# A change to a kernel

A Trainium2 kernel in raw Bass. Each change is traced through the code before it is run; then its result is given, and at the end why.

## The inputs

From the reference program:

~~~python
kernel_name = 'mk_hybrid_d1_jaxref_r4_8e6346'
~~~

The reference program's inputs, by name, type and shape:

~~~text
L0_attn_a_x: float32 [16, 512, 256]
L0_attn_a_time_maa_x: float32 [1, 1, 256]
L0_attn_a_time_maa_w: float32 [1, 1, 256]
L0_attn_a_time_maa_k: float32 [1, 1, 256]
L0_attn_a_time_maa_v: float32 [1, 1, 256]
L0_attn_a_time_maa_r: float32 [1, 1, 256]
L0_attn_a_maa_w1: float32 [256, 128]
L0_attn_a_maa_w2: float32 [4, 32, 256]
L0_attn_a_decay_w1: float32 [256, 64]
L0_attn_a_decay_w2: float32 [64, 256]
L0_attn_a_time_decay: float32 [1, 1, 256]
L0_attn_a_time_faaaa: float32 [1, 16, 1, 1, 16]
L0_attn_a_Wr: float32 [256, 256]
L0_attn_a_Wk: float32 [256, 256]
L0_attn_a_Wv: float32 [256, 256]
L0_attn_a_Wo: float32 [256, 256]
L0_attn_a_ln_g: float32 [256]
L0_attn_a_ln_b: float32 [256]
L0_attn_b_Wq: float32 [256, 256]
L0_attn_b_Wk: float32 [256, 256]
L0_attn_b_Wv: float32 [256, 256]
L0_attn_b_Wb: float32 [256, 8]
L0_attn_b_ln_w: float32 [256]
L0_attn_b_ln_b: float32 [256]
L0_ffn_router_weight: float32 [16, 256]
L0_ffn_e_bias: float32 [16]
L0_ffn_gate_w: float32 [16, 128, 256]
L0_ffn_up_w: float32 [16, 128, 256]
L0_ffn_down_w: float32 [16, 256, 128]
L0_ffn_sh_gate_w: float32 [256, 256]
L0_ffn_sh_up_w: float32 [256, 256]
L0_ffn_sh_down_w: float32 [256, 256]
~~~

## The kernel

This version passes the check below. Parts that the changes do not touch are left out, as marked.

~~~python
import concourse.bass as bass
from concourse import mybir
from contextlib import ExitStack
B, T, C = 16, 512, 256
P = 128
NT = T // P
NH = C // P
E, EH = 16, 128
NS = 2
NE = NS + E
RH, RN, RQ = 16, 16, 64
DH, DN, DQ = 8, 32, 32
EPS = 1e-5
BIG = 1e9
FULL = 2.0 ** 15
XS = FULL / C ** 0.5
ROUTE = 2.5
# ... lines 18 to 26 stand in the diff
        if e > 0:
            yield from (("d", e - 1, 0), ("d", e - 1, 1))
    yield from (("d", NE - 1, 0), ("d", NE - 1, 1))
def merged(stages, counts):
# ... lines 31 to 49 left out
            2, 4, 2, 0, 4, 0, 4, 2,
            2, 4, 2, 0, 4, 0, 4, 2, 4, 0, 0]
def stages_b():
# ... lines 53 to 68 stand in the diff
    for step in order:
        for named in stages:
            if step[0] in named:
                named[step[0]](*step[1:])
def hybrid_layers(nc, x, maa, maa_w1, maa_w2, decay_w1, decay_w2, time_decay, u_col, w_rkvo, ln_a,
# ... lines 74 to 79 left out
    with ctx:
        copies = [0]
        def sb(name, shape, dt=f32, stack=ctx):
            if stack is not ctx:
                name = f"{name}_{copies[0]}"
            return stack.enter_context(nc.sbuf_tensor(name, shape, dt))
        f16 = mybir.dt.float16
        WG, WU = (sb(n, [P, 2, NH, NE * EH], f16) for n in ("WG", "WU"))
        WD = sb("WD", [EH, 2, NE, C], f16)
# ... lines 89 to 100 left out
        WKV, WQB = sb("WKV", [P, NH, 2 * C]), sb("WQB", [P, NH, C + DH])
        LNB = sb("LNB", [P, 2, C])
        K32 = {k: sb("c_" + k, [P, n]) for k, n in CONST32.items() if k != "lane_eye"}
        K16 = {k: sb("c_" + k, [P, n], bf16) for k, n in CONST16.items()}
        XR, X1, X2, X3 = (sb(n, [P, NT, C]) for n in ("XR", "X1", "X2", "X3"))
# ... lines 106 to 112 stand in the diff
        MAT = sb("MAT", [P, DQ, DQ])
        DW2, TD = (MAT[0:64, 8 * k:8 * k + 8, :].rearrange("p a b -> p (a b)") for k in range(2))
        a_dram = nc.dram_tensor("a_scratch", (P, DQ, DQ), f32).ap()
        t_dram = nc.dram_tensor("t_scratch", (P, DQ, DQ), f32).ap()
        ident, identb = K32["ident"], K16["identb"]
        banks = [ctx.enter_context(nc.psum_tensor(f"bank{i}", [P, 512], f32)) for i in range(8)]
# ... lines 119 to 121 left out
        def sem(name):
            sems[name] = ctx.enter_context(nc.semaphore(name))
            return sems[name]
        loaded = sem("loaded")
        n_var, n_rstd = sem("norm_var"), sem("norm_rstd")
        d_chain, p_chain, a_chain = sem("dve_chain"), sem("pool_chain"), sem("act_chain")
# ... lines 128 to 135 stand in the diff
            "ffn_gate", "ffn_up", "ffn_spread", "ffn_tanh", "ffn_gate_read", "ffn_hidden", "ffn_down"))
        f_res, f_out = sem("ffn_result"), sem("ffn_stored")
        filled = sem("ring_filled")
        emptied = [sem(f"ring{i}_emptied") for i in range(3)]
        x_in = sem("x_loaded")
        r_xt, r_xx = sem("r_xt"), sem("r_xx")
        f_eq = sem("ffn_equals")
        r_mixin, r_m, r_half, r_mixed, r_proj = (sem(n) for n in ("r_mix_in", "r_tanh", "r_half_mixed", "r_mixed", "r_projected"))
        r_dt, r_we, r_dec, r_ws = (sem(n) for n in ("r_decay_tanh", "r_rate", "r_decays", "r_chunk_decay"))
        r_k, r_v, r_r, r_kt, r_prod, r_rx = (sem(n) for n in ("r_k", "r_v", "r_rT", "r_kT", "r_product", "r_spread"))
        r_wm, r_e, r_p, r_kw, r_s, r_kv = (sem(n) for n in ("r_rate_masked", "r_weights", "r_scores", "r_kw", "r_state", "r_kv"))
        r_yn, r_yt, r_used = (sem(n) for n in ("r_y_norm", "r_yT", "r_scores_used"))
        r_yv, r_yr = sem("r_y_var"), sem("r_y_rstd")
        r_wx = sem("r_rate_by_channel")
        d_xt, d_vb, d_kb, d_vbb = (sem(n) for n in ("d_xt", "d_values_silu", "d_keys_by_beta", "d_values_by_beta"))
        d_ov, d_or, d_kc = sem("d_out_var"), sem("d_out_rstd"), sem("d_k_copied")
        d_zero, d_kx = sem("d_spread_cleared"), sem("d_keys_spread")
        d_qk, d_sq, d_ss, d_rn, d_kh, d_pt, d_turn, d_exp, d_a, d_st = (sem(n) for n in (
# ... lines 154 to 161 stand in the diff
        def end_block():
            copies[0] += 1
            nc.sync.sem_clear(every_sem)
# ... lines 165 to 167 left out
            def link(ins):
                count[0] += 1
                ins.then_inc(chain, 1)
                eng.wait_ge(chain, count[0])
            return link
        with nc.Block() as block:
            staged = ExitStack()
            G32, U32 = (sb(n, [P, NH, NE * EH], f32, staged) for n in ("g32", "u32"))
            SQ = WD[:, :, :, :].rearrange("p s e n -> p (s e n)").bitcast(f32).rearrange("p (a n) -> p a n", a=NH)
            D32 = sb("d32", [EH, NE, C], f32, staged)
            ONE = sb("one", [P, 1], f32, staged)
# ... lines 179 to 184 left out
            def _(sp):
                sp.dma_start(G32[:, :, :], gate.rearrange("(a p) n -> p a n", p=P)).then_inc(w_in[0], 16)
# ... lines 187 to 205 left out
                at = 0
                for k, cols in CONST32.items():
                    dst = INV[:, :, :].rearrange("p a b -> p (a b)") if k == "lane_eye" else K32[k][:, :]
                    sp.dma_start(dst, c32[:, at:at + cols]).then_inc(loaded, 16)
                    at += cols
                    n += 16
                at = 0
                for k, cols in CONST16.items():
                    sp.dma_start(K16[k][:, :], c16[:, at:at + cols]).then_inc(loaded, 16)
# ... lines 215 to 221 left out
                sp.sem_inc(x_in, 1)
                for weights in w_in:
                    sp.wait_ge(weights, 16)
            @block.tensor
# ... lines 226 to 236 stand in the diff
                pe.transpose(banks[1][0:2 * NE, 0:P], NM[:, :], ident[:, :]).then_inc(w_norm, 1)
                pe.wait_ge(w_max, 1)
                pe.matmul(banks[2][:, 0:2 * NE], MB[:, :], ident[0:2 * NE, 0:2 * NE], start=True, stop=True)\
                  .then_inc(w_norm, 1)
                pe.wait_ge(w_turn, 2)
                pe.transpose(banks[3][0:1, 0:P], DM[:, :], ident[:, :]).then_inc(w_norm, 1)
                pe.wait_ge(w_max, 2)
                pe.matmul(banks[4][:, 0:1], DXB[:, :], ident[0:1, 0:1], start=True, stop=True).then_inc(w_norm, 1)
            @block.scalar
            def _(act):
                act.wait_ge(w_in[0], 16)
                act.activation(SQ[:, :, :], G32[:, :, :], ACT.Square).then_inc(w_sq, 1)
                act.wait_ge(w_in[1], 16)
# ... lines 250 to 259 stand in the diff
                act.copy(WD[:, 0, :, :], D32[:, :, :]).then_inc(w_hi, 1)
            @block.gpsimd
            def _(pool):
# ... lines 263 to 269 stand in the diff
                pool.wait_ge(p_chain, 2)
                pool.wait_ge(x_in, 1)
                pool.wait_ge(w_root, 1)
                for m in range(2):
                    last = pool.tensor_tensor(RN_[:, m * NE:m * NE + NE], N2[:, m * NE:m * NE + NE],
                                              K32["nhalf"][:, 0:NE], ALU.pow)
                last.then_inc(p_chain, 1)
                for n, (w16, w32) in enumerate(((WG[:, :, :, :], G32[:, :, :]), (WU[:, :, :, :], U32[:, :, :]))):
                    pool.wait_ge(w_hi, n + 1)
                    pool.tensor_tensor(w16[:, 1], w32, w16[:, 0], ALU.subtract).then_inc(w_lo, 1)
                    if n == 0:
                        pool.wait_ge(w_root, 2)
                        pool.tensor_tensor(DR[:, :], DB[:, :], K32["nhalf"][:, 0:1], ALU.pow).then_inc(p_chain, 1)
# ... lines 283 to 288 stand in the diff
                link(dve.tensor_reduce(DWM[64:65, :], TD[0:1, :].rearrange("p (h n) -> p h n", n=RN), AX.X, ALU.add))
                dve.tensor_scalar(DWM[0:64, :], DWM[0:64, :], 1.0 / RN, None, ALU.mult)
                dve.tensor_scalar(DWM[64:65, :], DWM[64:65, :], 1.0 / RN, None, ALU.mult)
                for a in range(NH):
                    dve.tensor_scalar(UB[:, a, :], K32["same16"][:, :], UC[:, a:a + 1], None, ALU.mult)
                dve.wait_ge(w_norm, 2)
                dve.tensor_scalar(N2[:, :], banks[0][:, 0:2 * NE], TINY, None, ALU.max).then_inc(w_root, 1)
                dve.wait_ge(w_root, 1)
                dve.wait_ge(p_chain, 3)
                dve.tensor_tensor(NM[:, :], N2[:, :], RN_[:, :], ALU.mult).then_inc(w_turn, 1)
                dve.wait_ge(w_turn, 1)
                link(dve.tensor_tensor(NN[:, 0:NE], NM[:, 0:NE], NM[:, NE:], ALU.mult))
                link(dve.tensor_tensor(RR[:, 0:NE], RN_[:, 0:NE], RN_[:, NE:], ALU.mult))
                dve.wait_ge(w_norm, 3)
                link(dve.tensor_reduce(MX[:, :], banks[1][0:2 * NE, 0:P], AX.X, ALU.max))
                dve.tensor_copy(MB[:, :], MX[:, :].to_broadcast([2 * NE, P])).then_inc(w_max, 1)
                dve.wait_ge(w_norm, 4)
                link(dve.tensor_scalar(MS[:, :], banks[2][:, 0:2 * NE], 1.0 / FULL, None, ALU.mult))
                link(dve.reciprocal(RS[:, :], MS[:, :]))
                g4, u4 = (w[:, :, :].rearrange("p a (e n) -> p a e n", n=EH) for w in (G32, U32))
                def scale(w4, m):
                    for a in range(NH):
# ... lines 311 to 321 stand in the diff
                dve.tensor_scalar(FH[:, :], FH[:, :], 0.5 * HS / (XS * XS), None, ALU.mult)
# ... lines 323 to 328 stand in the diff
                dve.tensor_copy(DXB[:, :], DX[0:1, :].to_broadcast([1, P])).then_inc(w_max, 1)
                dve.wait_ge(w_norm, 6)
# ... lines 331 to 337 stand in the diff
                dve.wait_ge(w_hi, 3)
                dve.tensor_tensor(WD[:, 1, :, :], D32[:, :, :], WD[:, 0, :, :], ALU.subtract).then_inc(w_lo, 1)
# ... lines 340 to 343 left out
        def measure(dve, link, src, tiles):
# ... lines 345 to 351 left out
            dve.tensor_scalar(ve[:, a:b, 0], mv[:, a:b, 1], EPS, None, ALU.add).then_inc(n_var, 1)
        def standardise(dve, link, src, dst, tiles, turn):
            a, b = tiles
            dve.wait_ge(n_rstd, turn)
# ... lines 356 to 362 left out
        def root(pool, tiles, turn):
            a, b = tiles
            pool.wait_ge(n_var, turn)
            pool.tensor_tensor(ve[:, a:b, 1], ve[:, a:b, 0], K32["nhalf"][:, 0:b - a], ALU.pow).then_inc(n_rstd, 1)
            pool.wait_ge(n_rstd, turn)
        class Ffn:
            def __init__(self, tag, src, dst, stack, spare=None, lo_on_pool=True):
                self.lo_on_pool = lo_on_pool
                def t(n, shape, dt=f32):
                    return sb(f"{tag}_{n}", shape, dt, stack)
# ... lines 373 to 376 left out
                self.lt = t("lt", [E, T])
                self.sc, self.scb, self.gs, self.rk, self.wt, self.cw = (
# ... lines 379 to 385 stand in the diff
                for a, bank in enumerate((YA, YB)):
                    for t in range(NT):
                        last = pe.transpose(bank[:, t * P:t * P + P], NF[:, t, a * P:a * P + P], ident[:, :])
# ... lines 389 to 455 left out
            def act_gate(self, act, e, a):
# ... lines 457 to 461 left out
                act.activation(self.th[:, :], GB[:, :], ACT.Tanh, scale=FG[:, e:e + 1]).then_inc(f_tanh, 1)
            def act_hi(self, act, e):
# ... lines 464 to 466 left out
                act.copy(self.hp[:, e % 2, 0, :], self.h[:, :]).then_inc(f_hi, 1)
# ... lines 468 to 471 left out
            def lo(self, eng, e):
# ... lines 473 to 485 left out
            def dve_ranks(self, dve, link, values, n, low, ranks_out):
                v = values.rearrange("p (t e) -> p t e", e=n)
                mine = v.unsqueeze(3).to_broadcast([P, NT, n, n])
                other = v.unsqueeze(2).to_broadcast([P, NT, n, n])
                gt, eq = self.gt[:, :, 0:n, 0:n], self.eq[:, :, 0:n, 0:n]
                dve.tensor_tensor(gt, other, mine, ALU.is_gt)
                link(dve.tensor_tensor(eq, other, mine, ALU.is_equal))
                lo = low.rearrange("p (a b) -> p a b", b=n).unsqueeze(1).to_broadcast([P, NT, n, n])
                link(dve.tensor_tensor(eq, eq, lo, ALU.mult))
                link(dve.tensor_tensor(gt, gt, eq, ALU.add))
                link(dve.tensor_reduce(ranks_out.rearrange("p (t e) -> p t e", e=n), gt, AX.X, ALU.add))
            def dve_rank_groups(self, dve, link):
# ... lines 498 to 500 left out
                sc4 = self.sc[:, :].rearrange("p (t e) -> p t e", e=E)
                link(dve.tensor_tensor(self.scb[:, :].rearrange("p (t e) -> p t e", e=E), sc4,
                                       EB[:, :].unsqueeze(1).to_broadcast([P, NT, E]), ALU.add))
                g4 = self.scb[:, :].rearrange("p (g e) -> p g e", e=4)
                dve.tensor_tensor(self.pair[:, :, 0:3], g4[:, :, 0:3], g4[:, :, 1:4], ALU.add)
# ... lines 506 to 517 stand in the diff
                link(dve.tensor_reduce(self.sum[:, 0:NT], cw4, AX.X, ALU.add))
                link(dve.tensor_scalar(self.sum[:, 0:NT], self.sum[:, 0:NT], 1e-20, None, ALU.add))
                link(dve.reciprocal(self.sum[:, NT:], self.sum[:, 0:NT]))
                link(dve.tensor_tensor(cw4, cw4, self.sum[:, NT:].unsqueeze(2).to_broadcast([P, NT, E]), ALU.mult))
# ... lines 522 to 526 left out
                dve.tensor_copy(C3[:, :, 2 * E:3 * E], cw4).then_inc(f_c3, 1)
# ... lines 528 to 549 left out
            def dve_out(self, dve):
                dve.wait_ge(f_dn, NE)
                for n, bank in enumerate((YA, YB)):
                    dve.scalar_tensor_tensor(self.dst[:, 2 * n:2 * n + 2, :], bank[:, :].rearrange("p (t c) -> p t c", c=C),
                                             FO[:, :], self.src[:, 2 * n:2 * n + 2, :], ALU.mult, ALU.add).then_inc(f_res, 1)
# ... lines 555 to 560 left out
        def rwkv_ffn(rwkv_to=X1, ffn_rows=(X3, X3), norm_row=True, stores=()):
# ... lines 562 to 566 left out
            with ExitStack() as stack:
                def t(n, shape, dt=f32):
                    return sb("a_" + n, shape, dt, stack)
                if rwkv:
# ... lines 571 to 579 left out
                    RX = t("rx", [P, NH, 8, P])
# ... lines 581 to 586 left out
                if ffn_on:
                    spare = [RX[:, a, :, :].rearrange("p h n -> p (h n)") for a in range(NH)] if rwkv else None
# ... lines 589 to 597 left out
                TURN = turns([name for step in ORDER_A for name in fills(step)])
                def bank(name):
                    return RING[TURN[name] % 3]
                def take(pe, name):
                    n = TURN[name]
                    if n >= 3:
                        pe.wait_ge(emptied[n % 3], n // 3)
                    return RING[n % 3]
                def wait_fill(eng, name):
                    eng.wait_ge(filled, TURN[name] + 1)
                    return bank(name)
                def empty(name):
                    return emptied[TURN[name] % 3]
                with nc.Block() as block:
# ... lines 612 to 620 left out
                    def _(pe):
# ... lines 622 to 669 left out
                        def decays():
# ... lines 671 to 675 left out
                            for i in range(NT):
                                for a in range(NH):
                                    rates = WX[:, i * C + a * P:i * C + a * P + P]
                                    at = 128 + a * 8 + 2 * i
# ... lines 680 to 695 left out
                        def scores(i):
                            pe.wait_ge(r_kt, 2)
                            pe.wait_ge(r_rx, 2 * i + 2)
                            for a in range(NH):
                                b = take(pe, ("score", i, a))
                                for c in range(2):
                                    at = i * P + c * RQ
# ... lines 703 to 705 left out
                        def carried(i, c):
                            b, at = bank(("y", i)), i * P + c * RQ
# ... lines 708 to 712 left out
                        def intra(i):
# ... lines 714 to 716 left out
                            for c in range(2):
                                rows = slice(c * RQ, c * RQ + RQ)
# ... lines 719 to 753 left out
                        stages = dict(mix_in=mix_in, mix_first=mix_first, mix=mix, use=use, decay_rates=decay_rates,
# ... lines 755 to 758 left out
                    def _(act):
# ... lines 760 to 821 left out
                        stages = dict(mix_in=mix_in, mix_first=mix_first, use=use, decay_rates=decay_rates, decays=decays,
# ... lines 823 to 825 left out
                    def _(dve):
# ... lines 827 to 909 left out
                        stages = dict(mix_in=mix_in, mix=mix, decay_rates=decay_rates, scores=scores,
# ... lines 911 to 914 left out
                    def _(pool):
# ... lines 916 to 923 left out
                        def spread(i):
# ... lines 925 to 932 left out
                        def decayed(i):
# ... lines 934 to 938 left out
                            for c in range(2):
                                rows = slice(c * RQ, c * RQ + RQ)
# ... lines 941 to 965 left out
                            pool.tensor_tensor(yve[:, i, 1:2], yve[:, i, 0:1], K32["nhalf"][:, 0:1], ALU.pow)\
# ... lines 967 to 972 left out
                        stages = dict(decays=decays, prep=prep, scores=scores, inter=inter, turn_y=turn_y,
# ... lines 974 to 977 left out
        def delta_ffn(delta_to=X3, ffn_rows=(X1, X2), load_row=None, store_row=None):
# ... lines 979 to 981 left out
            with ExitStack() as stack:
                def t(n, shape, dt=f32):
                    return sb("b_" + n, shape, dt, stack)
# ... lines 985 to 991 stand in the diff
                    TMP = QX[:, :, :, :].rearrange("p a h n -> p (a h n)").rearrange("p (c j) -> p c j", j=DQ)
                    AS = t("as", [P, 2, C])
                    PT = t("pT", [P, NT, DH, DQ])
                    TI = t("ti", [P, NT, DH, DQ])
                    S = t("s", [P, NH, P])
                    O = ND
                spare = [v.rearrange("p a b -> p (a b)") for v in
                         (MAT[:, :, :], TI[:, :, :, :].rearrange("p t h j -> p (t h) j"))] if delta else None
                ffn = Ffn("fb", *ffn_rows, stack, spare)
# ... lines 1001 to 1007 stand in the diff
                    n = TURN[name]
                    if n >= 3:
                        pe.wait_ge(emptied[n % 3], n // 3)
                    return RING[n % 3]
                def wait_fill(eng, name):
                    eng.wait_ge(filled, TURN[name] + 1)
                    return RING[TURN[name] % 3]
                def empty(name):
                    return emptied[TURN[name] % 3]
                def uses(k):
                    return len([n for n in TURN.values() if n % 3 == k])
                with nc.Block() as block:
                    @block.sync
                    def _(sp):
# ... lines 1022 to 1044 left out
                        for c in range(4):
                            for i in range(NT):
                                sp.dma_start(TI[32 * c:32 * c + 32, i, :, :], t_v[c][:, i, :, :]).then_inc(d_tld, 16)
                        sp.wait_ge(d_tld, 16 * 16)
                    @block.tensor
                    def _(pe):
                        def project_in():
                            for a in range(NH):
# ... lines 1053 to 1055 left out
                                last.then_inc(filled, 1)
                        def project(i):
# ... lines 1058 to 1061 left out
                            last.then_inc(filled, 1)
# ... lines 1063 to 1066 left out
                            last.then_inc(filled, 1)
                        def turn(i):
                            pe.wait_ge(d_kh, i + 1)
                            b = take(pe, ("t1", i))
                            for a in range(NH):
                                pe.transpose(b[:, a * P:a * P + P], Q[:, i, a * P:a * P + P], ident[:, :])
                                last = pe.transpose(b[:, C + a * P:C + a * P + P], KH[:, i, a * P:a * P + P], ident[:, :])
                            last.then_inc(filled, 1)
# ... lines 1075 to 1081 stand in the diff
                            pe.wait_ge(d_kx, 4 * i + 4)
                            pe.wait_ge(d_exp, i + 1)
                            b = take(pe, ("ap", i))
                            for c in range(4):
                                rows, toks = slice(32 * c, 32 * c + 32), slice(i * P + 32 * c, i * P + 32 * c + 32)
                                for a in range(NH):
                                    pe.matmul(b[rows, a * P:a * P + P], KBT[:, a, toks], KX[:, a, :, rows], start=True, stop=True)
                                    last = pe.matmul(b[rows, C + a * P:C + a * P + P], KHT[:, a, toks], QX[:, a, :, rows],
                                                     start=True, stop=True)
                            last.then_inc(filled, 1)
                        def key_state(g):
                            rows, toks = slice(32 * (g % 4), 32 * (g % 4) + 32), slice(g * 32, g * 32 + 32)
# ... lines 1094 to 1115 stand in the diff
                                pe.wait_ge(d_os, i)
                            for a in range(NH):
                                pe.matmul(outputs(g)[:, a * P:a * P + P], QT[:, a, g * 32:g * 32 + 32], S[:, a, :],
                                          start=a == 0, stop=False)
                        def values(g):
# ... lines 1121 to 1124 left out
                            if c == 3:
                                last.then_inc(d_o, 1)
                        def update(g):
                            i, c = g // 4, g % 4
                            pe.wait_ge(d_vs, g + 1)
                            if g < 15:
                                for a in range(NH):
                                    last = pe.matmul(SP[:, a * P:a * P + P], KH[:, i, a * P:a * P + P],
                                                     VP[:, c, a * P:a * P + P], start=g == 0 and a == 0,
                                                     stop=True, skip_group_check=True)
# ... lines 1135 to 1142 stand in the diff
                        link = linker(act, a_chain)
                        def project_in():
                            for a in range(NH):
                                b = wait_fill(act, f"x{a}")
                                act.copy(XT[:, a, :], b[:, :]).then_inc(d_xt, 1)
                                act.wait_ge(d_xt, a + 1)
                                act.sem_inc(empty(f"x{a}"), 1)
                        def project(i):
# ... lines 1151 to 1153 left out
                            act.activation(SQ[:, :], b[:, 0:C], ACT.Square).then_inc(d_sq, 1)
                            if i >= 2:
                                act.wait_ge(d_vbb, i - 1)
                            act.copy(KH[:, i, :], b[:, 0:C]).then_inc(d_kc, 1)
# ... lines 1158 to 1160 left out
                            act.copy(Q[:, i, :], b[:, 0:C]).then_inc(d_qk, 1)
                            act.wait_ge(d_qk, i + 1)
                            act.sem_inc(empty(("qb", i)), 1)
                        def turn(i):
                            b = wait_fill(act, ("t1", i))
                            toks = slice(i * P, i * P + P)
                            act.copy(QT[:, :, toks], b[:, 0:C].rearrange("p (a n) -> p a n", a=NH)).then_inc(d_turn, 1)
                            act.copy(KHT[:, :, toks], b[:, C:2 * C].rearrange("p (a n) -> p a n", a=NH)).then_inc(d_turn, 1)
                            if i == 0:
                                act.wait_ge(d_zero, 1)
                            else:
                                act.wait_ge(filled, TURN["ap", i - 1] + 1)
                            for h in range(4):
                                rows = slice(DN * h, DN * h + DN)
# ... lines 1175 to 1178 left out
                            act.sem_inc(empty(("t1", i)), 1)
                            b = wait_fill(act, ("t2", i))
                            act.copy(KBT[:, :, toks], b[:, 0:C].rearrange("p (a n) -> p a n", a=NH)).then_inc(d_turn, 1)
                            act.wait_ge(d_turn, 3 * i + 3)
                            act.sem_inc(empty(("t2", i)), 1)
                        def pairs(i):
                            b = wait_fill(act, ("ap", i))
# ... lines 1186 to 1201 stand in the diff
                    def _(dve):
                        link = linker(dve, d_chain)
                        def project(i):
# ... lines 1205 to 1211 left out
                            dve.tensor_tensor(VB[:, i, :], b[:, C:2 * C], SG[:, i % 2, 0:C], ALU.mult).then_inc(d_vb, 1)
                            dve.wait_ge(d_vb, i + 1)
                            dve.sem_inc(empty(("kv", i)), 1)
                            dve.wait_ge(d_kc, i + 1)
                            dve.wait_ge(d_rn, i + 1)
                            kh = KH[:, i, :].rearrange("p (h n) -> p h n", n=DN)
                            dve.tensor_tensor(kh, kh, SS[:, i, 1, :].unsqueeze(2).to_broadcast([P, DH, DN]), ALU.mult)\
                               .then_inc(d_kh, 1)
                        def pairs(i):
# ... lines 1221 to 1226 left out
                            dve.sem_inc(empty(("ap", i)), 1)
                        def invert(r):
                            if r == 1:
                                link(dve.memset(S[:, :, :], 0.0))
                                dve.sem_inc(d_s, 1)
# ... lines 1232 to 1236 left out
                                                         MAT[:, r, a:r].unsqueeze(1).to_broadcast([P, b - a, r - a]), ALU.mult)
                            link(last)
                            for a, b in parts:
# ... lines 1240 to 1252 stand in the diff
                                dve.tensor_tensor(S[:, :, :], SP[:, 0:C].rearrange("p (a n) -> p a n", a=NH),
                                                  K32["same32"][:, :].unsqueeze(1).to_broadcast([P, NH, P]), ALU.mult)\
                                   .then_inc(d_s, 1)
                        def finish(i, part):
                            o = O[:, i, :]
                            if part == 0:
                                dve.wait_ge(d_os, i + 1)
                                link(dve.bn_stats(ostats[:, i, :], o))
                                link(dve.bn_aggr(omv[:, i, :], ostats[:, i, :]))
                                dve.tensor_scalar(ove[:, i, 0:1], omv[:, i, 1:2], EPS, None, ALU.add).then_inc(d_ov, 1)
# ... lines 1263 to 1272 left out
                                measure(dve, link, delta_to, (i, i + 1))
                            else:
                                standardise(dve, link, delta_to, NF, (i, i + 1), x3_turn(i))
# ... lines 1276 to 1282 stand in the diff
                    @block.gpsimd
                    def _(pool):
                        def project(i):
                            pool.wait_ge(d_ss, i + 1)
# ... lines 1287 to 1295 stand in the diff
                            vb = VB[:, i, :].rearrange("p (h n) -> p h n", n=DN)
                            pool.tensor_tensor(vb, vb, beta, ALU.mult).then_inc(d_vbb, 1)
                        def turn(i):
                            pool.wait_ge(d_turn, 3 * i + 1)
                            if i >= 1:
                                pool.wait_ge(filled, TURN["ap", i - 1] + 1)
                            toks = slice(i * P, i * P + P)
# ... lines 1303 to 1310 left out
                                pool.tensor_tensor(ove[:, i, 1:2], ove[:, i, 0:1], K32["nhalf"][:, 0:1], ALU.pow)\
# ... lines 1312 to 1316 left out
                        stages = dict(project=project, turn=turn, finish=finish)
# ... lines 1318 to 1364 left out
def constants():
# ... lines 1366 to 1368 left out
    same = chunk[:, None] == chunk[None, :]
    eye = np.eye(P)
    mats = {
# ... lines 1372 to 1374 left out
        "earlier": q[:, None] < np.arange(RQ)[None, :],
        "chunks": -(chunk[:, None] == np.arange(2)[None, :]).astype(np.float32),
        "heads8": p[:, None] // RN == np.arange(8)[None, :],
        "same16": p[:, None] // RN == p[None, :] // RN,
# ... lines 1379 to 1386 stand in the diff
    c32 = np.concatenate([np.asarray(mats[k], np.float32) for k in CONST32], 1)
# ... lines 1388 to 1394 stand in the diff
    import concourse.bacc as bacc
    from concourse.bass_utils import run_bass_kernel_spmd as run
    i = {k[3:]: np.asarray(v) for k, v in inputs.items()}
    def halves(v):
# ... lines 1399 to 1402 left out
    c32, c16 = constants()
# ... lines 1404 to 1430 left out
~~~

## The check

Each version is built for the chip and then run in the instruction-level simulator with its race detector on. The run must end, and the outputs must be finite and agree with the reference within bounds. A version can fail by a data race, a semaphore race, a deadlock, NaN or inf, wrong values, a read of memory that it has not written, or a refusal by the build. The simulator fills memory that was never written with NaN and refuses most reads of bytes that still belong to an earlier tile.

## Change 1, to the kernel above

~~~diff
--- before.py
+++ after.py
@@ -18,9 +18,8 @@
 HS = FULL / (C * ROUTE)
 TINY = 1e-30
 CONST32 = {"ident": 128, "before": 128, "after": 128, "earlier": RQ, "chunks": 2, "heads8": 8,
-           "same16": 128, "same32": 128, "heads4": 4, "causal": DQ, "group_low": 16,
-           "expert_low": 256, "nhalf": 32, "lane_eye": DQ * DQ}
-CONST16 = {"identb": 128, "forbid": 512, "pick": E * P}
+           "same16": 128, "same32": 128, "heads4": 4, "causal": DQ, "nhalf": 32, "lane_eye": DQ * DQ}
+CONST16 = {"identb": 128, "forbid": 512, "pick": E * P, "group_low": 16, "expert_low": 256}
 def experts_in_order():
     for e in range(NE):
         yield from (("g", e, 0), ("g", e, 1), ("u", e, 0), ("u", e, 1))
@@ -53,16 +52,16 @@
     s = [("project_in",), ("ffn_turn",), ("project", 0), ("route",), ("project", 1), ("turn", 0), ("rank_groups",),
          ("project", 2), ("pairs", 0), ("turn", 1), ("project", 3), ("pairs", 1), ("turn", 2), ("rank_experts",),
          ("pairs", 2), ("turn", 3), ("pairs", 3), ("weigh",), ("parts",)]
-    s += [("invert", r) for r in range(1, DQ)] + [("norm_x",)]
+    s += [("invert", r) for r in range(1, DQ)] + [("norm_x",), ("apply", 0), ("apply", 1)]
     for g in range(T // DQ + 5):
         if g < T // DQ:
-            s += [("key_state", g), ("solve", g), ("update", g)]
+            s += [("key_state", g), ("query", g), ("update", g)]
         if g >= 8 and g % 4 == 0:
             s += [("finish", g // 4 - 2, 4)]
         if 4 <= g < 20:
             s += [("finish", g // 4 - 1, g % 4)]
     return s
-COUNTS_B = [0, 0, 0, 0, 2, 0, 2, 0, 2, 0, 2, 0, 0, 1, 0, 4, 0, 0, 3] + [1] * 11 + [2] * 20 + [10]
+COUNTS_B = [0, 0, 0, 0, 2, 0, 2, 0, 2, 0, 2, 0, 0, 1, 0, 4, 0, 0, 3] + [1] * 11 + [2] * 20 + [10, 0, 0]
 COUNTS_B += [n for g in range(21) for n in [1, 0, g % 3 == 1] * (g < 16) + [0] * (g >= 8 and g % 4 == 0) + [0] * (4 <= g < 20)]
 ORDER_A, ORDER_B = merged(stages_a(), COUNTS_A), merged(stages_b(), COUNTS_B)
 def follow(order, *stages):
@@ -106,7 +105,6 @@
         NR, NF, ND = (sb(n, [P, NT, C]) for n in ("NR", "NF", "ND"))
         stats, mv, ve = sb("stats", [P, NT, 6]), sb("mv", [P, NT, 2]), sb("ve", [P, NT, 2])
         KWP = sb("KWP", [P, 2, C])
-        RP = sb("RP", [P, 4, C])
         VP = sb("VP", [P, 4, C])
         INV = sb("INV", [P, DQ, DQ])
         C3 = sb("C3", [P, NT, P], bf16)
@@ -128,8 +126,8 @@
         f_tr, f_xt, f_xh, f_xl = (sem(n) for n in ("ffn_transposed", "ffn_xt", "ffn_xt_hi", "ffn_xt_lo"))
         f_hi, f_lo = sem("ffn_hidden_hi"), sem("ffn_hidden_lo")
         w_in = [sem(n) for n in ("gate_loaded", "up_loaded", "down_loaded")]
-        w_sq, w_norm, w_root, w_turn, w_max, w_all, w_scaled, w_hi, w_lo, w_dsq = (sem("w_" + n) for n in (
-            "squares", "norms", "roots", "turned", "maxima", "spread", "scaled", "hi", "lo", "down_squares"))
+        w_sq, w_norm, w_root, w_turn, w_max, w_all, w_scaled, w_hi, w_lo, w_dsq, w_half = (sem("w_" + n) for n in (
+            "squares", "norms", "roots", "turned", "maxima", "spread", "scaled", "hi", "lo", "down_squares", "halves"))
         f_lg, f_th, f_lt, f_c3, f_ct, f_cs = (sem(n) for n in (
             "ffn_logits", "ffn_logit_tanh", "ffn_logit_turned", "ffn_parts", "ffn_parts_turned", "ffn_parts_ready"))
         f_g, f_u, f_c, f_tanh, f_gd, f_h, f_dn = (sem(n) for n in (
@@ -154,8 +152,8 @@
             "d_evacuated", "d_squares", "d_sums", "d_rnorm", "d_keys", "d_causal", "d_turned", "d_spread", "d_pairs", "d_pairs_stored_even"))
         d_stores = [d_st, sem("d_pairs_stored_odd")]
         d_mat, d_inv, d_tst, d_tld = (sem(n) for n in ("d_problems", "d_inverse", "d_inverse_stored", "d_inverse_loaded"))
-        d_ks, d_r, d_v, d_vs, d_up, d_s, d_o, d_os = (sem(n) for n in (
-            "d_key_state", "d_rhs", "d_solved", "d_values", "d_updated", "d_state", "d_out", "d_out_read"))
+        d_wc, d_wk, d_ks, d_vs, d_up, d_s, d_o, d_os = (sem(n) for n in (
+            "d_chunk_solved", "d_keys_solved", "d_key_state", "d_values", "d_updated", "d_state", "d_out", "d_out_read"))
         numbers = [s.num for s in sems.values()]
         assert numbers == list(range(numbers[0], numbers[0] + len(numbers)))
         every_sem = range(numbers[0], numbers[-1] + 1)
@@ -226,11 +224,10 @@
             def _(pe):
                 pe.wait_ge(p_chain, 1)
                 for m in range(2):
-                    pe.wait_ge(w_sq, m + 1)
+                    pe.wait_ge(w_half, m + 1)
                     for e in range(NE):
-                        for a in range(NH):
-                            last = pe.matmul(banks[0][:, m * NE + e:m * NE + e + 1], SQ[:, a, e * EH:e * EH + EH],
-                                             ONE[:, :], start=a == 0, stop=a == NH - 1)
+                        last = pe.matmul(banks[0][:, m * NE + e:m * NE + e + 1], SQ[:, 0, e * EH:e * EH + EH],
+                                         ONE[:, :], start=True, stop=True)
                     last.then_inc(w_norm, 1)
                 pe.wait_ge(x_in, 1)
                 pe.wait_ge(w_turn, 1)
@@ -250,10 +247,10 @@
                 act.wait_ge(w_norm, 1)
                 act.activation(SQ[:, :, :], U32[:, :, :], ACT.Square).then_inc(w_sq, 1)
                 act.wait_ge(w_scaled, 1)
-                act.copy(WG[:, 0, :, :], G32[:, :, :]).then_inc(w_hi, 1)
-                act.wait_ge(w_scaled, 2)
                 act.activation(SQ[:, :, :].rearrange("p a n -> p (a n)"), D32[:, :, :].rearrange("p e n -> p (e n)"),
                                ACT.Square).then_inc(w_dsq, 1)
+                act.wait_ge(w_scaled, 2)
+                act.copy(WG[:, 0, :, :], G32[:, :, :]).then_inc(w_hi, 1)
                 act.wait_ge(w_scaled, 3)
                 act.copy(WU[:, 0, :, :], U32[:, :, :]).then_inc(w_hi, 1)
                 act.wait_ge(w_scaled, 4)
@@ -263,7 +260,6 @@
                 pool.memset(ONE[:, :], 1.0)
                 pool.memset(W2[:, :, :], 0.0).then_inc(p_chain, 1)
                 pool.memset(KWP[:, :, :], 0.0)
-                pool.memset(RP[:, :, :], 0.0)
                 pool.memset(VP[:, :, :], 0.0)
                 pool.memset(C3[:, :, :], 0.0)
                 pool.memset(DWM[:, :], 0.0).then_inc(p_chain, 1)
@@ -283,6 +279,9 @@
             @block.vector
             def _(dve):
                 link = linker(dve, d_chain)
+                for m in range(2):
+                    dve.wait_ge(w_sq, m + 1)
+                    dve.tensor_tensor(SQ[:, 0, :], SQ[:, 0, :], SQ[:, 1, :], ALU.add).then_inc(w_half, 1)
                 dve.wait_ge(x_in, 1)
                 dve.wait_ge(p_chain, 2)
                 link(dve.tensor_reduce(DWM[0:64, :], DW2[:, :].rearrange("p (h n) -> p h n", n=RN), AX.X, ALU.add))
@@ -311,11 +310,10 @@
                         last = dve.tensor_tensor(w4[:, a], w4[:, a], RS[:, m * NE:m * NE + NE].unsqueeze(2)
                                                  .to_broadcast([P, NE, EH]), ALU.mult)
                     last.then_inc(w_scaled, 1)
-                scale(g4, 0)
                 dve.wait_ge(w_in[2], 16)
                 dve.tensor_tensor(D32[:, :, :], D32[:, :, :], NN[:, 0:NE].unsqueeze(2).to_broadcast([P, NE, C]), ALU.mult)\
                    .then_inc(w_scaled, 1)
-                scale(u4, 1)
+                scale(g4, 0)
                 dve.tensor_scalar(FG[:, :], MS[:, 0:NE], 0.5 / XS, None, ALU.mult)
                 link(dve.tensor_tensor(FH[:, :], MS[:, 0:NE], MS[:, NE:], ALU.mult))
                 link(dve.tensor_tensor(FH[:, :], FH[:, :], RR[:, 0:NE], ALU.mult))
@@ -323,6 +321,7 @@
                 dve.wait_ge(w_dsq, 1)
                 link(dve.tensor_reduce(DM[:, :], SQ[:, :, :].rearrange("p a n -> p (a n)"), AX.X, ALU.max))
                 dve.sem_inc(w_turn, 1)
+                scale(u4, 1)
                 dve.wait_ge(w_norm, 5)
                 link(dve.tensor_reduce(DX[0:1, :], banks[3][0:1, 0:P], AX.X, ALU.max))
                 link(dve.tensor_scalar(DX[0:1, :], DX[0:1, :], TINY, None, ALU.max))
@@ -331,7 +330,6 @@
                 dve.tensor_copy(DB[:, :], banks[4][:, 0:1]).then_inc(w_root, 1)
                 dve.wait_ge(p_chain, 4)
                 link(dve.tensor_scalar(DR[:, :], DR[:, :], FULL, None, ALU.mult))
-                dve.wait_ge(w_scaled, 3)
                 dve.tensor_scalar(D32[:, :, :], D32[:, :, :], DR[:, :], None, ALU.mult).then_inc(w_scaled, 1)
                 link(dve.reciprocal(FO[:, :], DR[:, :]))
                 dve.tensor_scalar(FO[:, :], FO[:, :], 1.0 / HS, None, ALU.mult)
@@ -379,7 +377,7 @@
                     t(n, [P, NT * E]) for n in ("sc", "scb", "gs", "rk", "wt", "cw"))
                 self.pair, self.sum = t("pair", [P, NT * 4, 6]), t("sum", [P, 2 * NT])
                 spare = spare or (t("gt", [P, 1024])[:, :], t("eq", [P, 1024])[:, :])
-                self.gt, self.eq = (v.rearrange("p (t a b) -> p t a b", a=E, b=E) for v in spare)
+                self.gt, self.eq = (v.bitcast(bf16)[:, 0:NT * E * E].rearrange("p (t a b) -> p t a b", a=E, b=E) for v in spare)
                 self.x32 = spare[0].rearrange("p (a t) -> p a t", a=NH)
                 self.c3t = t("c3t", [P, T], bf16)
             def pe_turn(self, pe):
@@ -506,12 +504,12 @@
                 dve.tensor_tensor(self.pair[:, :, 3:5], g4[:, :, 0:2], g4[:, :, 2:4], ALU.add)
                 link(dve.tensor_tensor(self.pair[:, :, 5:6], g4[:, :, 0:1], g4[:, :, 3:4], ALU.add))
                 link(dve.tensor_reduce(self.gs[:, 0:16], self.pair[:, :, :], AX.X, ALU.max))
-                self.dve_ranks(dve, link, self.gs[:, 0:16], 4, K32["group_low"][:, :], self.rk[:, 0:16])
+                self.dve_ranks(dve, link, self.gs[:, 0:16], 4, K16["group_low"][:, :], self.rk[:, 0:16])
                 link(dve.tensor_scalar(self.gs[:, 16:32], self.rk[:, 0:16], 1.5, None, ALU.is_lt))
                 link(dve.tensor_tensor(self.wt[:, :].rearrange("p (g e) -> p g e", e=4), g4,
                                        self.gs[:, 16:32].unsqueeze(2).to_broadcast([P, 16, 4]), ALU.mult))
             def dve_rank_experts(self, dve, link):
-                self.dve_ranks(dve, link, self.wt[:, :], E, K32["expert_low"][:, :], self.rk[:, :])
+                self.dve_ranks(dve, link, self.wt[:, :], E, K16["expert_low"][:, :], self.rk[:, :])
             def dve_weigh(self, dve, link):
                 link(dve.scalar_tensor_tensor(self.cw[:, :], self.rk[:, :], 3.5, self.sc[:, :], ALU.is_lt, ALU.mult))
                 cw4 = self.cw[:, :].rearrange("p (t e) -> p t e", e=E)
@@ -985,7 +983,7 @@
                 if delta:
                     XT = t("xt", [P, NH, T])
                     ostats, omv, ove = (t(n, [P, NT, k]) for n, k in (("ost", 6), ("omv", 2), ("ove", 2)))
-                    Q, KH, KB, VB = t("q", [P, NT, C]), t("kh", [P, NT, C]), t("kb", [P, 2, C]), t("vb", [P, NT, C])
+                    Q, KH, KB, VB = t("q", [P, NT, C]), t("kh", [P, NT, C]), t("kb", [P, NT, C]), t("vb", [P, NT, C])
                     SQ, SG, SS = t("sq", [P, C]), t("sg", [P, 2, C + DH]), t("ss", [P, NT, 2, DH])
                     QT, KHT, KBT = t("qT", [P, NH, T]), t("khT", [P, NH, T]), t("kbT", [P, NH, T])
                     QX, KX = t("qx", [P, NH, 4, P]), t("kx", [P, NH, 4, P])
@@ -1001,7 +999,7 @@
                 def fills(step):
                     n = step[1] if len(step) > 1 else None
                     return {"project_in": ["x0", "x1"], "project": [("kv", n), ("qb", n)],
-                            "turn": [("t1", n), ("t2", n)], "pairs": [("ap", n)]}.get(step[0], [])
+                            "turn": [("t1", n), ("t2", n)], "pairs": [("ap", n)], "apply": [("wk", n), ("wv", n)]}.get(step[0], [])
                 TURN = turns([name for step in ORDER_B for name in fills(step)])
                 KS, OB, SP = RING
                 def take(pe, name):
@@ -1075,7 +1073,7 @@
                             b = take(pe, ("t2", i))
                             pe.wait_ge(d_kb, i + 1)
                             for a in range(NH):
-                                last = pe.transpose(b[:, a * P:a * P + P], KB[:, i % 2, a * P:a * P + P], ident[:, :])
+                                last = pe.transpose(b[:, a * P:a * P + P], KB[:, i, a * P:a * P + P], ident[:, :])
                             last.then_inc(filled, 1)
                         def pairs(i):
                             pe.wait_ge(d_turn, 3 * i + 3)
@@ -1094,22 +1092,41 @@
                             if g == 0:
                                 for k in range(3):
                                     pe.wait_ge(emptied[k], uses(k))
+                                pe.wait_ge(d_wk, NT)
                             pe.wait_ge(d_s, g + 1)
                             for a in range(NH):
                                 last = pe.matmul(KS[rows, a * P:a * P + P], KBT[:, a, toks], S[:, a, :], start=True, stop=True)
                             last.then_inc(d_ks, 1)
+                        def apply(n):
+                            if n == 0:
+                                pe.wait_ge(d_tld, 16 * 16)
+                                pe.wait_ge(d_vbb, NT)
+                            b = take(pe, ("wk", n))
+                            for c in range(4):
+                                rows = slice(32 * c, 32 * c + 32)
+                                for j in range(2):
+                                    for h in range(DH):
+                                        at = j * C + (h // 4) * P + 32 * c
+                                        last = pe.matmul(b[32 * (h % 4):32 * (h % 4) + 32, at:at + 32],
+                                                         KB[rows, 2 * n + j, 32 * h:32 * h + 32], TI[rows, 2 * n + j, h, :],
+                                                         start=True, stop=True)
+                                if c < 3:
+                                    last.then_inc(d_wc, 1)
+                                    pe.wait_ge(d_wc, 3 * n + c + 1)
+                            last.then_inc(filled, 1)
+                            b = take(pe, ("wv", n))
+                            for j in range(2):
+                                for c in range(4):
+                                    rows = slice(32 * c, 32 * c + 32)
+                                    for h in range(DH):
+                                        at = j * C + 32 * h
+                                        last = pe.matmul(b[rows, at:at + 32], TI[rows, 2 * n + j, h, :],
+                                                         VB[rows, 2 * n + j, 32 * h:32 * h + 32], start=True, stop=True)
+                            last.then_inc(filled, 1)
                         def outputs(g):
                             return OB[32 * (g % 4):32 * (g % 4) + 32, 0:C]
-                        def solve(g):
+                        def query(g):
                             i, c = g // 4, g % 4
-                            rows = slice(32 * c, 32 * c + 32)
-                            pe.wait_ge(d_r, g + 1)
-                            if g == 0:
-                                pe.wait_ge(d_tld, 16 * 16)
-                            for h in range(DH):
-                                last = pe.matmul(KS[rows, C + 32 * h:C + 32 * h + 32], TI[:, i, h, :],
-                                                 RP[:, c, 32 * h:32 * h + 32], start=True, stop=True)
-                            last.then_inc(d_v, 1)
                             if c > 0:
                                 values(g - 1)
                             elif i > 0:
@@ -1135,8 +1152,8 @@
                                 last.then_inc(d_up, 1)
                             if c == 3:
                                 values(g)
-                        stages = dict(project_in=project_in, project=project, turn=turn, pairs=pairs, key_state=key_state,
-                                      solve=solve, update=update)
+                        stages = dict(project_in=project_in, project=project, turn=turn, pairs=pairs, apply=apply,
+                                      key_state=key_state, query=query, update=update)
                         follow(ORDER_B, ffn.on_tensor(pe) if ffn else {}, stages if delta else {})
                     @block.scalar
                     def _(act):
@@ -1186,16 +1203,19 @@
                             if i >= 2:
                                 act.wait_ge(d_stores[i % 2], 64 * (i // 2))
                             act.copy(AS[:, i % 2, :], b[:, 0:C]).then_inc(d_a, 1)
-                        def solve(g):
-                            c = g % 4
-                            rows = slice(32 * c, 32 * c + 32)
-                            act.wait_ge(d_v, g + 1)
-                            act.copy(VP[rows, c, :], KS[rows, C:2 * C]).then_inc(d_vs, 1)
+                        def apply(n):
+                            b = wait_fill(act, ("wk", n))
+                            for j in range(2):
+                                toks = slice((2 * n + j) * P, (2 * n + j) * P + P)
+                                act.copy(KBT[:, :, toks], b[:, j * C:j * C + C].rearrange("p (a n) -> p a n", a=NH))\
+                                   .then_inc(d_wk, 1)
+                            act.wait_ge(d_wk, 2 * n + 2)
+                            act.sem_inc(empty(("wk", n)), 1)
                         def update(g):
                             if g % 4 == 3:
                                 act.wait_ge(d_o, g // 4 + 1)
                                 act.copy(O[:, g // 4, :], OB[:, 0:C]).then_inc(d_os, 1)
-                        stages = dict(project_in=project_in, project=project, turn=turn, pairs=pairs, solve=solve,
+                        stages = dict(project_in=project_in, project=project, turn=turn, pairs=pairs, apply=apply,
                                       update=update)
                         follow(ORDER_B, ffn.on_scalar(act) if ffn else {}, stages if delta else {})
                     @block.vector
@@ -1240,13 +1260,15 @@
                                 last = dve.tensor_reduce(INV[:, a:b, r], TMP[:, a:b, a:r], AX.X, ALU.add, negate=True)
                             last.then_inc(d_inv, 1)
                             dve.wait_ge(d_inv, r)
+                        def apply(n):
+                            b = wait_fill(dve, ("wv", n))
+                            link(dve.tensor_copy(VB[:, 2 * n:2 * n + 2, :], b[:, :].rearrange("p (t c) -> p t c", c=C)))
+                            dve.sem_inc(empty(("wv", n)), 1)
                         def key_state(g):
                             i, c = g // 4, g % 4
                             rows = slice(32 * c, 32 * c + 32)
                             dve.wait_ge(d_ks, g + 1)
-                            if g == 0:
-                                dve.wait_ge(d_vbb, NT)
-                            dve.tensor_tensor(RP[rows, c, :], VB[rows, i, :], KS[rows, 0:C], ALU.subtract).then_inc(d_r, 1)
+                            dve.tensor_tensor(VP[rows, c, :], VB[rows, i, :], KS[rows, 0:C], ALU.subtract).then_inc(d_vs, 1)
                         def update(g):
                             if g < 15:
                                 dve.wait_ge(d_up, g + 1)
@@ -1276,7 +1298,7 @@
                         def norm_x():
                             dve.wait_ge(x_in, 16)
                             normalise(dve, link, XR, NR, (0, NT), 1)
-                        stages = dict(project=project, pairs=pairs, invert=invert, key_state=key_state, update=update,
+                        stages = dict(project=project, pairs=pairs, invert=invert, apply=apply, key_state=key_state, update=update,
                                       finish=finish)
                         always = {"norm_x": norm_x} if loads else {}
                         follow(ORDER_B, ffn.on_vector(dve, link) if ffn else {}, stages if delta else {}, always)
@@ -1287,9 +1309,7 @@
                             pool.tensor_tensor(SS[:, i, 1, :], SS[:, i, 0, :], K32["nhalf"][:, 0:DH], ALU.pow).then_inc(d_rn, 1)
                             beta = SG[:, i % 2, C:C + DH].unsqueeze(2).to_broadcast([P, DH, DN])
                             pool.wait_ge(d_kh, i + 1)
-                            if i >= 2:
-                                pool.wait_ge(filled, TURN["t2", i - 2] + 1)
-                            pool.tensor_tensor(KB[:, i % 2, :].rearrange("p (h n) -> p h n", n=DN),
+                            pool.tensor_tensor(KB[:, i, :].rearrange("p (h n) -> p h n", n=DN),
                                                KH[:, i, :].rearrange("p (h n) -> p h n", n=DN), beta, ALU.mult)\
                                 .then_inc(d_kb, 1)
                             pool.wait_ge(d_vb, i + 1)
@@ -1379,8 +1399,6 @@
         "same32": p[:, None] // DN == p[None, :] // DN,
         "heads4": p[:, None] // DN == np.arange(4)[None, :],
         "causal": np.arange(DQ)[None, :] >= (p % DQ)[:, None],
-        "group_low": np.tile((np.arange(4)[None, :] < np.arange(4)[:, None]).reshape(1, -1), (P, 1)),
-        "expert_low": np.tile((np.arange(E)[None, :] < np.arange(E)[:, None]).reshape(1, -1), (P, 1)),
         "nhalf": np.full((P, 32), -0.5),
         "lane_eye": np.tile(np.eye(DQ).reshape(1, -1), (P, 1)),
     }
@@ -1388,7 +1406,9 @@
     forbid = np.where(np.arange(RQ)[None, :] <= q[:, None], -BIG, 0.0)
     pick = [(p[:, None] % E == e) & (p[:, None] < 3 * E) & np.ones((1, P), bool) for e in range(E)]
     b16 = mybir.dt.np(mybir.dt.bfloat16)
-    c16 = np.concatenate([eye, np.tile(forbid, (1, 8)), np.concatenate(pick, 1)], 1).astype(b16)
+    group_low = np.tile((np.arange(4)[None, :] < np.arange(4)[:, None]).reshape(1, -1), (P, 1))
+    expert_low = np.tile((np.arange(E)[None, :] < np.arange(E)[:, None]).reshape(1, -1), (P, 1))
+    c16 = np.concatenate([eye, np.tile(forbid, (1, 8)), np.concatenate(pick, 1), group_low, expert_low], 1).astype(b16)
     return np.ascontiguousarray(c32), np.ascontiguousarray(c16)
 def kernel(**inputs):
     import numpy as np
~~~

### Trace

1. Hunks in order:
   - Constants: `group_low` and `expert_low` move from CONST32 to CONST16.
   - `stages_b`: adds `("apply",0)`, `("apply",1)`, renames solve to query; COUNTS_B gains two zeros.
   - Buffers and semaphores: RP removed; `w_half`, `d_wc`, `d_wk` added; `d_r`, `d_v` removed.
   - Block 0: DVE adds the SQ halves, PE sums one half; D32 is scaled before G32, U32 later; `wait_ge(w_scaled, 3)` and the RP memset removed.
   - Ffn: `gt`/`eq` become bf16 views of the spares.
   - Delta: KB grows from 2 to 4 slots; four ring fills added; PE `apply`, ACT `apply` (KBT), DVE `apply` (VB), DVE `key_state` now writes VP.
   - Pool: the `filled` wait before KB removed.
   - `constants()`: the two masks appended to c16.

2. Does c16 still match its slices? CONST16 order is identb 128, forbid 512 (RQ=64, times 8), pick 2048, group_low 16, expert_low 256. The concatenation has the same order and widths. CONST32 has two loads fewer and CONST16 two more, so the `loaded` total is unchanged. The masks are 0/1, exact in bf16. Columns agree.

3. Do counts match stages? The initial list has 19 entries and 19 counts; 31 inverts match 11+20; norm_x takes 10; the applies take 0, 0. The per-g lists still start with three entries (key_state, query, update) against `[1, 0, g%3==1]`. Aligned.

4. Space: RP frees 4096 bytes per partition, KB adds 2048, the masks save 544. Use shrinks. One semaphore more in total.

5. Block 0, SQ. ACT Square(G32) makes w_sq=1; DVE waits 1, adds halves, w_half=1; PE waits 1, 18 matmuls, w_norm=1; ACT waits 1 and overwrites SQ; w_sq=2, DVE adds, w_half=2, PE, w_norm=2. Can DVE block the rest by waiting first? Those waits need only the loads, ONE (p_chain 1) and this chain. No cycle. The D32 Square overwrites SQ after w_scaled 1, which DVE issues after w_norm 2, so PE has read the second set. Columns use start=True, stop=True, with nothing to accumulate.

6. Block 0, reordered scaling. w_scaled is 1 for D32, 2 for G32, 3 for U32, 4 for D32 again. ACT waits 1 before Square(D32), 2 before the WG copy, 3 before WU, 4 before WD. Each matches. Does removing the w_scaled 3 wait leave D32's second in-place multiply unordered after the first? The Trainium skill (VectorE: DVE Perf Modes) says the DRAIN after every DVE op does not make same-engine read-after-write safe. However, DVE waited `w_dsq` 1, which ACT raises after waiting w_scaled 1, so the first D32 write is complete and ACT's D32 read too. The WD copy overwrites SQ only after w_scaled 4, later than the linked DM reduce. Pool waits w_hi 1, then w_root 2 for DR; DVE reaches w_root 2 without needing pool's p_chain 4. PE's w_turn 2 comes from sem_inc after the link. No deadlock.

7. bf16 ranks. `spare` holds 1024 fp32, so 2048 bf16, and the first 1024 = 4*16*16 are taken. Comparisons read fp32 values and write 0/1; eq*low and gt+eq stay 0/1; the reduce writes fp32 `rk`, at most 15. Links order eq and gt. No low-precision accumulation, and ties are still decided in fp32.

8. `apply` algebra. Old: values = sum_s TI[s,q] RP[s,n], RP = VB − KB·S. New wk: lhsT KB[32 tokens, 32 channels], rhs TI[32 tokens, 32 q] gives out[d,q] = W transposed. Check h=5, c=2, j=1: partitions 32..63, columns 256+128+64=448..479. ACT splits columns 256..511 as (a n): a=1, n=64..95, token 64+q of tile 2n+1. KBT wants channel 5*32=160, i.e. a=1, partition 32. Correct. wv writes b[32c.., j*256+32h..] = T·VB, and DVE copies it to VB[:, 2n+j, 32h..]. VP = T·VB − W·S equals the old result. Both fills cover all 128 partitions and 512 columns, so the evacuations read only written bytes.

9. `apply` operands: both operands of every matmul start at 32c, output at a multiple of 32, free size 32. The Trainium skill (TensorE) allows starts 0/32/64/96. Could wk matmuls from different row tiles collide in one bank and quadrant? Each c ends with d_wc and a wait: n=0 waits 1,2,3, n=1 waits 4,5,6; increments 3 per n agree. Within one c only column tiles differ. After c=3 the next matmul goes to another bank.

10. wv has no wait between c=0 (row tile 0) and c=1 (row tile 32) in the same bank. Outputs are rows 0..31 and 32..63, different quadrants; the same quadrant is reached only by the same row tile (j=0,c and j=1,c). The Trainium skill (PSUM) quotes AWS that different row tiles may not access one bank at once, yet its measured collision is per bank × quadrant, and it calls different quadrants of one bank clean for pairs of engines. This is a residual risk, not a demonstrated collision.

11. Ring. Old fills 2+8+8+4=22, then wk0, wv0, wk1, wv1 at turns 22..25: banks 1, 2, 0, 1. Turn 25 reuses wk0's bank, waiting emptied[1] ≥ 8; prior uses 1,4,...,22 are eight. ACT apply(0) gives the last. key_state(0) waits uses(k): 9, 9, 8. Each bank is emptied once per fill. Closed.

12. Overwrites. KB: turn(i) waits d_kb i+1 up to 4 before apply; with four slots none is reused, so the dropped pool wait has no object. VB: PE waits d_vbb 4; DVE overwrites tiles 2n, 2n+1 after wv is filled. KBT: pairs' matmuls precede wk in PE order and complete in order, and ACT waits that fill; key_state waits d_wk 4 = 2+2. TI: PE waits d_tld 256, before wk0.

13. Main loop. g=0: d_s 1, KS written, d_ks 1, DVE writes VP, d_vs 1, PE update, d_up 1, DVE writes S, d_s 2. g=5: key_state waits d_s 6, raised after DVE's KS read. VP slot c was last read for g−4, by matmuls issued before key_state(g), and DVE waits d_ks. g=15: d_vs 16, no d_up, values run in update. The query reads S after d_s, and DVE rewrites S only after d_up. VP off-rows remain zero from block 0.

14. Forecast: no wrong count, alias or operand was found. The riskiest new access is wv's unsynchronised row tiles in one bank; `b[rows, ...]` with the same `rows` as its inputs keeps them in separate quadrants. A pass is expected, with a PSUM conflict as the remaining doubt.

Verdict before the run: it passes the check (chance of passing: 79 in 100).

### Result

The version passed the check.

## Why change 1 passed

A near version failed with a data race:

~~~text
PsumBankConflict: PSUM bank conflict (core 0): PE WRITE(bank6) and the earlier PE WRITE(bank6) both use PSUM bank 6, partitions 0-31, and nothing orders them: the earlier instruction is PE instruction #1511 and engine PE is only synchronized with PE instructions through #1484. PSUM collision: two Tensor Engine matmuls from different row tiles (stationary operands at SBUF partitions 0 and 32, tiling mode 32x32) write the same PSUM bank quadrant (partitions 0-31 and 0-31) without ordering. The PE array runs different row tiles of one tiling mode concurrently; on trn2 this is NRT error 1004 (PSUM_COLLISION) at 4 or more fp32 columns per matmul and silently wrong sums at 1-2 columns.
[cut]
~~~

From that version to this one:

~~~diff
--- before.py
+++ after.py
@@ -153,6 +153,6 @@
         d_stores = [d_st, sem("d_pairs_stored_odd")]
         d_mat, d_inv, d_tst, d_tld = (sem(n) for n in ("d_problems", "d_inverse", "d_inverse_stored", "d_inverse_loaded"))
-        d_wk, d_ks, d_vs, d_up, d_s, d_o, d_os = (sem(n) for n in (
-            "d_keys_solved", "d_key_state", "d_values", "d_updated", "d_state", "d_out", "d_out_read"))
+        d_wc, d_wk, d_ks, d_vs, d_up, d_s, d_o, d_os = (sem(n) for n in (
+            "d_chunk_solved", "d_keys_solved", "d_key_state", "d_values", "d_updated", "d_state", "d_out", "d_out_read"))
         numbers = [s.num for s in sems.values()]
         assert numbers == list(range(numbers[0], numbers[0] + len(numbers)))
@@ -1103,7 +1103,7 @@
                                 pe.wait_ge(d_vbb, NT)
                             b = take(pe, ("wk", n))
-                            for j in range(2):
-                                for c in range(4):
-                                    rows = slice(32 * c, 32 * c + 32)
+                            for c in range(4):
+                                rows = slice(32 * c, 32 * c + 32)
+                                for j in range(2):
                                     for h in range(DH):
                                         at = j * C + (h // 4) * P + 32 * c
@@ -1111,4 +1111,7 @@
                                                          KB[rows, 2 * n + j, 32 * h:32 * h + 32], TI[rows, 2 * n + j, h, :],
                                                          start=True, stop=True)
+                                if c < 3:
+                                    last.then_inc(d_wc, 1)
+                                    pe.wait_ge(d_wc, 3 * n + c + 1)
                             last.then_inc(filled, 1)
                             b = take(pe, ("wv", n))
~~~

The easiest place to break is the `("wk", n)` product in PE `apply`. Chunk `c` chooses the row tile, because `KB[rows, ...]` and `TI[rows, ...]` start at partition `32*c`. The output partitions are `32 * (h % 4)`, whatever `c` is, so every chunk writes all four quadrants of one bank. Different columns do not separate them.

The deciding rule is in the message: different row tiles of one tiling mode run concurrently and must not write one bank quadrant unordered. The Trainium skill's PSUM page records the same measured error. PE issue order is not enough.

The near version had `j` outside `c` and no wait between chunks. Its message names stationary partitions 0 and 32, both writing partitions 0-31 of bank 6. Likely these are `c = 0` and `c = 1` of a `wk` fill.

This version makes `c` the outer loop. After each of the first three chunks it has `last.then_inc(d_wc, 1)` and `pe.wait_ge(d_wc, 3 * n + c + 1)`. The waits are 1, 2, 3 and then 4, 5, 6. One increment on the last of a chunk's 16 matmuls suffices, since the skill's TensorE page says matmuls complete in program order. The `wv` product needs no such wait under the message's rule, because its output `rows` equal its input `rows`.

The trace in hindsight. The forecast was right. Step 9 decided it: it asked about row tiles meeting in one bank and quadrant, and closed that with the `d_wc` waits.

One phrase there is false: "Each c ends with d_wc and a wait". The code has `if c < 3`, so only chunks 0, 1 and 2 do. Chunk 3 ends in `filled`, and the next matmuls use another ring bank, as the same step goes on to say.

Step 14 ranks `wv` as the riskiest access. The near run shows the guarded `wk` product failing without its waits. The pass settles that the checker accepts the `wv` layout. It does not settle the AWS wording, quoted in step 10, that bars different row tiles from one bank at the same time; no chip run of `wv` is shown.

To carry over. When a matmul is split into 32-row contractions, compare the operands' start partitions with the output's quadrant. Where different row tiles of one tiling mode write one bank quadrant, look for a completion wait or an explicit drain between them, even on the same engine and in different columns.
